# A change to a kernel

A Trainium2 kernel in Tile for eight cores. Each change is traced through the code before it is run; then its result is given, and at the end why.

## The inputs

From the reference program:

~~~python
kernel_name = 'mk_xattn_ffn_d1_seqx_r2_a8d380'
~~~

The reference program's inputs, by name, type and shape, before any split over the cores:

~~~text
x: bfloat16 [2, 1024, 2048]
ctx_4096: bfloat16 [2, 2048, 2048]
L0_xattn_x1_scale: bfloat16 [1]
L0_xattn_x1_zp: bfloat16 [1]
L0_xattn_x2_scale: bfloat16 [1]
L0_xattn_x2_zp: bfloat16 [1]
L0_ffn_gate: bfloat16 [8, 16]
L0_ffn_kernel: bfloat16 [2048, 2048]
L0_ffn_bias: bfloat16 [2048]
L0_ffn_lora_A: bfloat16 [16, 32, 2048]
L0_ffn_lora_B: bfloat16 [16, 2048, 32]
L0_ffn_lora_A_shared: bfloat16 [32, 2048]
L0_ffn_lora_B_shared: bfloat16 [2048, 32]
~~~

## The kernel

This version passes the check below.

~~~python
import concourse.bass as bass
from concourse import mybir
from concourse.libnrt import CoreAddress, logical_to_physical_core_id, get_dma_mask_from_physical
ALL = ("core_a", "core_b", "hbm")
F32 = mybir.dt.float32
F16 = mybir.dt.float16
BF16 = mybir.dt.bfloat16
OP = mybir.AluOpType
ACT = mybir.ActivationFunctionType
ENG = mybir.EngineType
PSUM = bass.MemoryType.PSUM
P = 128
D = 2048
KT = 16
NCH = 4
CH = 512
EPS = 1e-5
MAGIC = 1024.0
LAG = 1
NOUT = 14
def input_shard_spec():
    return {
        "x": ("core_a", ("core_b", "hbm"), None),
        "ctx_4096": ("core_a", None, None),
        "L0_ffn_lora_A": (None, None, ALL),
        "L0_ffn_lora_B": (None, ALL, None),
        "L0_ffn_lora_A_shared": (None, ALL),
        "L0_ffn_lora_B_shared": (ALL, None),
    }
def kernel(tc, ins, outs):
    nc = tc.nc
    x = ins["x"][:, :, :].rearrange("b (m p) d -> (b m) p d", p=P)
    ctx = ins["ctx_4096"][:, :, :].rearrange("b (k p) d -> (b k) p d", p=P)
    w = ins["L0_ffn_kernel"][:, :].rearrange("(k p) (n c) -> n p k c", p=P, c=CH)
    out = outs[0][:, :, :].rearrange("b s d -> (b s) d").rearrange("(r m p) d -> m p r d", m=2, p=P)
    is0 = nc.sync.partition_id() == 0
    groups = [list(range(8))]
    with (
        tc.tile_pool(name="const", bufs=1) as cst,
        tc.tile_pool(name="main", bufs=1) as big,
        tc.tile_pool(name="acc", bufs=6, space=PSUM) as accp,
        tc.tile_pool(name="tp", bufs=2, space=PSUM) as tpp,
        tc.manual_schedule(engines={ENG.PE, ENG.DVE, ENG.Activation, ENG.SP, ENG.Pool}),
    ):
        V, S, G, T = nc.vector, nc.scalar, nc.gpsimd, nc.tensor
        off = 0
        def at(shape, dt, name):
            nonlocal off
            n = {F32: 4, F16: 2, BF16: 2}[dt]
            for s in shape[1:]:
                n *= s
            t = big.tile(shape, dt, name=name, offset=off)
            off += (n + 31) // 32 * 32
            return t
        q2 = [at([P, D], F16, f"q2_{k}") for k in range(KT)]
        w_sb = [at([P, KT, CH], BF16, f"w_{n}") for n in range(NCH)]
        minoff = off
        qns = [at([P, D], F16, f"qn_{m}") for m in range(2)]
        q1t = at([P, KT, 2 * P], F16, "q1t")
        xs = [at([P, D], BF16, f"x_{m}") for m in range(2)]
        x1 = [at([P, D], F32, f"x1_{m}") for m in range(2)]
        hoff = off
        h = [at([P, D], BF16, f"h_{m}") for m in range(2)]
        ht = at([P, KT, 2 * P], BF16, "ht")
        off = hoff
        la = at([P, 4, 256], BF16, "la")
        gm = at([P, 4, 8, 32], BF16, "gm")
        lb = at([P, 1024], BF16, "lb")
        sbt = at([P, 8, 8, 8], BF16, "sbt")
        off = 0
        recv = at([P, 7, 2, D], BF16, "recv")
        off = minoff
        mine = [at([P, D], BF16, f"mine_{m}") for m in range(2)]
        def c_(shape, dt, name):
            return cst.tile(shape, dt, name=name)
        scrow = c_([1, 4], BF16, "scrow")
        gT = c_([16, 8], BF16, "gT")
        las = c_([32, 256], BF16, "las")
        lbs = c_([P, 2, 32], BF16, "lbs")
        aeff = c_([P, KT, 64], BF16, "aeff")
        baug = c_([65, D], BF16, "baug")
        for c0, c1 in ((0, 512), (512, 1024), (1024, 2048)):
            nc.sync.dma_start(out=xs[0][:, c0:c1], in_=x[0][:, c0:c1])
        for i, (q, k) in enumerate(((nc.scalar, "x1_scale"), (nc.scalar, "x1_zp"), (G, "x2_scale"), (G, "x2_zp"))):
            k = "L0_xattn_" + k
            q.dma_start(out=scrow[:, i : i + 1], in_=ins[k][:].unsqueeze(0))
        G.dma_start(out=gT[:], in_=ins["L0_ffn_gate"][:, :].rearrange("g n -> n g"))
        nc.sync.dma_start(out=q2[0][:].bitcast(BF16), in_=ctx[0])
        nc.sync.dma_start(out=xs[1][:], in_=x[1])
        nc.sync.dma_start(out=q2[1][:].bitcast(BF16), in_=ctx[1])
        nc.sync.dma_start(out=la[:], in_=ins["L0_ffn_lora_A"][:, :, :].rearrange("(c j) r i -> (j r) c i", c=4))
        nc.sync.dma_start(out=lb[:], in_=ins["L0_ffn_lora_B"][:, :, :].rearrange("n (oh ol) r -> (n oh) (ol r)", oh=8))
        nc.sync.dma_start(out=las[:], in_=ins["L0_ffn_lora_A_shared"][:, :])
        nc.sync.dma_start(out=lbs[:], in_=ins["L0_ffn_lora_B_shared"][:, :].rearrange("(t p) r -> p t r", p=P))
        for k in range(2, KT):
            nc.sync.dma_start(out=q2[k][:].bitcast(BF16), in_=ctx[k])
            if k == 4:
                nc.sync.dma_start(out=baug[64:65, :], in_=ins["L0_ffn_bias"][:].unsqueeze(0))
        for n in range(NCH):
            for q in range(4):
                nc.sync.dma_start(out=w_sb[n][:, 4 * q : 4 * q + 4, :], in_=w[n][:, 4 * q : 4 * q + 4, :])
        ones1 = c_([1, P], BF16, "ones1")
        G.memset(ones1[:], 1.0)
        idb = c_([P, P], BF16, "idb")
        id16 = c_([P, P], F16, "id16")
        for t in (idb, id16):
            G.memset(t[:], 1.0)
            G.affine_select(out=t[:], in_=t[:], compare_op=OP.is_equal, fill=0.0, base=0, pattern=[[-1, P]], channel_multiplier=1)
        ea = c_([16, 4, P], BF16, "ea")
        eav = ea[:].rearrange("n c p -> n (c p)")
        G.memset(eav, 1.0)
        G.affine_select(out=eav, in_=eav, compare_op=OP.is_ge, fill=0.0, base=0, pattern=[[1, 512]], channel_multiplier=-32)
        G.affine_select(out=eav, in_=eav, compare_op=OP.is_ge, fill=0.0, base=31, pattern=[[-1, 512]], channel_multiplier=32)
        eb = c_([16, P], BF16, "eb")
        G.memset(eb[:], 1.0)
        G.affine_select(out=eb[:], in_=eb[:], compare_op=OP.is_ge, fill=0.0, base=0, pattern=[[1, P]], channel_multiplier=-8)
        G.affine_select(out=eb[:], in_=eb[:], compare_op=OP.is_ge, fill=0.0, base=7, pattern=[[-1, P]], channel_multiplier=8)
        epst = c_([P, 1], F32, "epst")
        V.memset(epst[:], EPS)
        magt = c_([P, 1], F32, "magt")
        V.memset(magt[:], MAGIC)
        axt = [c_([65, P], BF16, f"axt{m}") for m in range(2)]
        for m in range(2):
            V.memset(axt[m][64:65, :], 1.0)
        dmy = c_([P, 1], F32, "dmy")
        S.activation(dmy[:], epst[:], ACT.Sqrt)
        d32f = c_([P, 32], F32, "d32f")
        d8f = c_([P, 8], F32, "d8f")
        i8 = c_([32, 8, 32], BF16, "i8")
        G.tensor_copy(i8[:], idb[0:32, 0:32].unsqueeze(1).broadcast_to([32, 8, 32]))
        psc = tpp.tile([P, 4], F32, name="tp")
        T.matmul(psc[:], ones1[:], scrow[:], start=True, stop=True)
        sf = c_([P, 4], F32, "sf")
        inv = c_([P, 4], F32, "inv")
        o12 = c_([P, 4], F32, "o12")
        inv1, inv2 = inv[:, 0:1], inv[:, 2:3]
        o1, o2 = o12[:, 1:2], o12[:, 3:4]
        def bn(st, src, n):
            V.bn_stats(st[:, n, :], src[:, n * CH : (n + 1) * CH])
        def stats(st, m, pre, between=None, scale=1.0, bias=None):
            mv = c_([P, 2], F32, f"{pre}mv{m}")
            V.bn_aggr(mv[:], st[:].rearrange("p n s -> p (n s)"))
            sd = c_([P, 1], F32, f"{pre}sd{m}")
            S.activation(sd[:], mv[:, 1:2], ACT.Sqrt, bias=epst[:] if bias is None else bias, scale=scale)
            if between:
                between()
            rstd = c_([P, 1], F32, f"{pre}rs{m}")
            V.reciprocal(rstd[:], sd[:])
            return mv, rstd
        a_st = [c_([P, NCH, 6], F32, f"ast{m}") for m in range(2)]
        b_st = [c_([P, NCH, 6], F32, f"bst{m}") for m in range(2)]
        bn(a_st[0], xs[0], 0)
        bn(a_st[0], xs[0], 1)
        V.reduce_sum(d32f[:], idb[:].rearrange("p (j r) -> p r j", r=32), axis=mybir.AxisListType.X)
        V.reduce_sum(d8f[:], idb[:].rearrange("p (j o) -> p o j", o=8), axis=mybir.AxisListType.X)
        bn(a_st[0], xs[0], 2)
        S.copy(sf[:], psc[:])
        S.activation(o12[:], psc[:], ACT.Identity, bias=magt[:])
        ssq = c_([P, 2], F32, "ssq")
        S.activation(ssq[:, 0:1], psc[:, 0:1], ACT.Square)
        S.activation(ssq[:, 1:2], psc[:, 0:1], ACT.Square, scale=EPS**0.5)
        bn(a_st[0], xs[0], 3)
        ss = c_([P, 1], F32, "ss")
        no1 = c_([P, 1], F32, "no1")
        nso2 = c_([P, 1], F32, "nso2")
        nD_o1 = c_([P, 1], F32, "nD_o1")
        G.tensor_scalar(no1[:], o1, -1.0, None, OP.mult)
        G.tensor_tensor(ss[:], sf[:, 0:1], sf[:, 2:3], OP.mult)
        G.tensor_scalar(nD_o1[:], o1, -float(D), None, OP.mult)
        G.tensor_scalar(nso2[:], o2, ss[:], -1.0, OP.mult, OP.mult)
        warm = accp.tile([P, P], F32, name="acc")
        def warm_up(n):
            for _ in range(n):
                T.matmul(warm[:], idb[:], idb[:], start=True, stop=True)
        warm_up(26)
        gmb = c_([P, 8, 8], BF16, "gmb")
        rep = c_([P, 5, 8], F32, "rep")
        def gate_mats():
            psr = tpp.tile([P, 5, 8], F32, name="tp")
            for c in range(4):
                T.matmul(psr[:, c, :], ea[:, c, :], gT[:], start=True, stop=True)
            T.matmul(psr[:, 4, :], eb[:], gT[:], start=True, stop=True)
            S.copy(rep[:], psr[:])
            for c in range(4):
                G.tensor_tensor(gm[:, c], rep[:, c, :].unsqueeze(2).broadcast_to([P, 8, 32]), d32f[:].unsqueeze(1).broadcast_to([P, 8, 32]), OP.mult)
            G.tensor_tensor(gmb[:], rep[:, 4, :].unsqueeze(2).broadcast_to([P, 8, 8]), d8f[:].unsqueeze(1).broadcast_to([P, 8, 8]), OP.mult)
        H = D // 2
        rsums = [c_([P, 1], F32, f"rsum{m}") for m in range(2)]
        def clip(t):
            V.tensor_scalar(t, t, MAGIC, MAGIC + 255.0, OP.max, OP.min)
        def quant_x(m, mv, rstd):
            a = rstd
            nb = c_([P, 1], F32, f"qnb{m}")
            V.scalar_tensor_tensor(nb[:], mv[:, 0:1], a[:], o1, OP.mult, OP.subtract)
            h0, h1 = slice(0, H), slice(H, D)
            V.tensor_scalar(qns[m][:, h0], xs[m][:, h0], a[:], nb[:], OP.mult, OP.subtract)
            V.tensor_scalar(qns[m][:, h1], xs[m][:, h1], a[:], nb[:], OP.mult, OP.subtract)
            clip(qns[m][:, h0])
            clip(qns[m][:, h1])
        def xtrans(m, g, pool):
            tp = pool.tile([P, 4, P], F16, name="tp" if pool is tpp else "acc")
            for j in range(4):
                k = 4 * g + j
                T.transpose(tp[:, j, :], qns[m][:, k * P : (k + 1) * P], id16[:])
            return tp
        def xevac(m, g, tp, on_act):
            dst = q1t[:, 4 * g : 4 * g + 4, m * P : (m + 1) * P]
            if on_act:
                S.activation(dst, tp[:], ACT.Identity, bias=no1[:])
            else:
                V.tensor_scalar(dst, tp[:], o1, None, OP.subtract)
        def rowsum(m):
            S.activation(qns[m][:], qns[m][:], ACT.Copy, accum_out=rsums[m][:])
        def x1_init(m):
            ncor = c_([P, 1], F32, f"ncor{m}")
            G.tensor_scalar(ncor[:], rsums[m][:], nD_o1[:], nso2[:], OP.add, OP.mult)
            G.tensor_scalar(x1[m][:], xs[m][:], ncor[:], 1.0, OP.add, OP.mult)
        def quant_dve(k):
            V.tensor_scalar(q2[k][:], q2[k][:].bitcast(BF16), inv2, o2, OP.mult, OP.add)
        def quant_pool(k):
            G.tensor_scalar(q2[k][:], q2[k][:].bitcast(BF16), inv2, o2, OP.mult, OP.add)
        def quant_act(k):
            S.activation(q2[k][:], q2[k][:].bitcast(BF16), ACT.Identity, bias=o2, scale=inv2)
        acc0 = [accp.tile([P, CH], F32, name="acc") for n in range(NCH)]
        acc1 = {}
        def g1(ps, k, m, n):
            T.matmul(ps[:], q1t[:, k, m * P : (m + 1) * P], q2[k][:, n * CH : (n + 1) * CH], start=(k == 0), stop=(k == KT - 1))
        def g1row(k, m):
            for n in range(NCH if m == 0 else 2):
                g1(acc0[n] if m == 0 else acc1[n], k, m, n)
        def ctx0h1():
            gate_mats()
            V.reciprocal(inv[:], sf[:])
            V.tensor_scalar(q2[0][:, H:], q2[0][:, H:].bitcast(BF16), inv2, o2, OP.mult, OP.add)
        mv, rstd = stats(a_st[0], 0, "a", between=ctx0h1, scale=ssq[:, 0:1], bias=ssq[:, 1:2])
        S.activation(q2[0][:, :H], q2[0][:, :H].bitcast(BF16), ACT.Identity, bias=o2, scale=inv2)
        quant_x(0, mv, rstd)
        tps = [xtrans(0, g, tpp if g < 2 else accp) for g in range(4)]
        clip(q2[0][:, :H])
        xevac(0, 0, tps[0], True)
        clip(q2[0][:, H:])
        for g in range(1, 4):
            xevac(0, g, tps[g], True)
        quant_pool(1)
        g1row(0, 0)
        bn(a_st[1], xs[1], 0)
        bn(a_st[1], xs[1], 1)
        bn(a_st[1], xs[1], 2)
        bn(a_st[1], xs[1], 3)
        sa = c_([P, 8, 2, 64], BF16, "sa")
        sb = c_([64, 8, 256], BF16, "sb")
        psa = accp.tile([P, 2, 8, 32], F32, name="acc")
        psas = accp.tile([P, 2, 8, 32], F32, name="acc")
        psb = tpp.tile([P, 8, 8, 8], F32, name="tp")
        psbs = tpp.tile([32, 256], F32, name="tp")
        for it in range(2):
            for c in range(4):
                T.matmul(psa[:, it].rearrange("p g r -> p (g r)"), la[:, c, it * P : (it + 1) * P], gm[:, c].rearrange("p g r -> p (g r)"), start=(c == 0), stop=(c == 3))
        for ch in range(8):
            T.matmul(psb[:, ch].rearrange("p g o -> p (g o)"), lb[:, ch * P : (ch + 1) * P], gmb[:].rearrange("p g o -> p (g o)"), start=True, stop=True)
        for t in range(2):
            T.matmul(psbs[:, t * P : (t + 1) * P], lbs[:, t, :], idb[:], start=True, stop=True)
        for it in range(2):
            T.matmul(psas[:, it].rearrange("p g r -> p (g r)"), las[:, it * P : (it + 1) * P], i8[:].rearrange("q g r -> q (g r)"), start=True, stop=True)
        quant_pool(2)
        mv, rstd = stats(a_st[1], 1, "a", between=lambda: clip(q2[1][:]), scale=ssq[:, 0:1], bias=ssq[:, 1:2])
        S.copy(sbt[:], psb[:])
        S.copy(sb[32:64, 0, :], psbs[:])
        S.copy(sa[:, :, :, 0:32], psa[:].rearrange("p t g r -> p g t r"))
        S.copy(sa[:, :, :, 32:64], psas[:].rearrange("p t g r -> p g t r"))
        quant_x(1, mv, rstd)
        g1row(1, 0)
        sbv = sb[0:32].rearrange("r g (o c q) -> r c g o q", c=8, q=4)
        for q in range(4):
            G.tensor_copy(sbv[:, :, :, :, q], sbt[32 * q : 32 * q + 32])
        G.tensor_copy(sb[32:64, 1:8, :], sb[32:64, 0, :].unsqueeze(1).broadcast_to([32, 7, 256]))
        with tc.collective(replica_groups=groups, shared_outs=[aeff[:], baug[0:64, :]], sems=2) as cc:
            inc = cc.remote_dma_broadcast_einops(aeff[:].rearrange("p (s t) r -> p s (t r)", t=2), sa[:].rearrange("p g t r -> p g (t r)"), remote_sem=cc.sems[0], rearrange="R P S F -> S P R F")
            cc.wait_inc(cc.sems[0], inc, acquire=[aeff[:]])
            inc = cc.remote_dma_broadcast_einops(baug[0:64, :].rearrange("p (s f) -> p s f", s=8), sb[:], remote_sem=cc.sems[1], rearrange="R P S F -> S P R F")
            cc.wait_inc(cc.sems[1], inc, acquire=[baug[0:64, :]])
        tp0 = xtrans(1, 0, tpp)
        xevac(1, 0, tp0, True)
        tp1 = xtrans(1, 1, tpp)
        xevac(1, 1, tp1, False)
        acc1[0] = accp.tile([P, CH], F32, name="acc")
        acc1[1] = accp.tile([P, CH], F32, name="acc")
        g1row(0, 1)
        g1row(1, 1)
        clip(q2[2][:])
        tp0 = xtrans(1, 2, tpp)
        xevac(1, 2, tp0, True)
        tp1 = xtrans(1, 3, tpp)
        xevac(1, 3, tp1, False)
        quant_dve(3)
        m1k = 2
        for k in range(2, KT):
            if k > 3:
                if k % 2 == 0:
                    quant_act(k)
                else:
                    quant_dve(k)
            if k > 2:
                clip(q2[k][:])
            if k < NOUT:
                g1row(k, 0)
            if k < KT - 1:
                while m1k <= k * (KT - LAG) // KT:
                    g1row(m1k, 1)
                    m1k += 1
            if k == 8:
                rowsum(0)
                x1_init(0)
            if k == 12:
                rowsum(1)
                x1_init(1)
        for n in range(NCH):
            for k in range(NOUT, KT):
                g1(acc0[n], k, 0, n)
        def evac1(m, n, ps):
            sl = slice(n * CH, (n + 1) * CH)
            V.scalar_tensor_tensor(x1[m][:, sl], ps[:], ss[:], x1[m][:, sl], OP.mult, OP.add)
            bn(b_st[m], x1[m], n)
        def ln2(m):
            mv, rstd = stats(b_st[m], m, "b")
            nmr = c_([P, 1], F32, f"nmr{m}")
            V.scalar_tensor_tensor(nmr[:], mv[:, 0:1], -1.0, rstd[:], OP.mult, OP.mult)
            V.tensor_scalar(h[m][:, :H], x1[m][:, :H], mv[:, 0:1], rstd[:], OP.subtract, OP.mult)
            S.activation(h[m][:, H:], x1[m][:, H:], ACT.Identity, bias=nmr[:], scale=rstd[:])
        def htrans(m, g):
            tp = tpp.tile([P, 4, P], BF16, name="tp")
            for j in range(4):
                k = 4 * g + j
                T.transpose(tp[:, j, :], h[m][:, k * P : (k + 1) * P], idb[:])
            S.copy(ht[:, 4 * g : 4 * g + 4, m * P : (m + 1) * P], tp[:])
        def lora_a1(m):
            ps = tpp.tile([P, 64], F32, name="tp")
            for k in range(KT):
                T.matmul(ps[:], ht[:, k, m * P : (m + 1) * P], aeff[:, k, :], start=(k == 0), stop=(k == KT - 1))
            ax = c_([P, 64], BF16, f"ax{m}")
            S.copy(ax[:], ps[:])
            return ax
        def lora_a2(m, ax):
            tp = tpp.tile([64, P], BF16, name="tp")
            T.transpose(tp[:], ax[:], idb[:])
            V.tensor_copy(axt[m][0:64, :], tp[:])
        for n in range(NCH):
            evac1(0, n, acc0[n])
        ln2(0)
        for n in range(2):
            for k in range(m1k, KT):
                g1(acc1[n], k, 1, n)
            evac1(1, n, acc1[n])
        for n in range(2, 4):
            ps = accp.tile([P, CH], F32, name="acc")
            for k in range(KT):
                g1(ps, k, 1, n)
                if n == 3 and k % 4 == 2:
                    htrans(0, k // 4)
            evac1(1, n, ps)
        chunks = []
        def g2(m, c0, c1, hooks={}):
            n = c0 // CH
            ps = accp.tile([P, c1 - c0], F32, name="acc")
            lo, hi = c0 - n * CH, c1 - n * CH
            for k in range(KT):
                if k in hooks:
                    hooks[k]()
                T.matmul(ps[:], ht[:, k, m * P : (m + 1) * P], w_sb[n][:, k, lo:hi], start=(k == 0), stop=False)
            T.matmul(ps[:], axt[m][:], baug[:, c0:c1], start=False, stop=True)
            V.tensor_tensor(mine[m][:, c0:c1], ps[:], x1[m][:, c0:c1], OP.add)
            chunks.append((m, slice(c0, c1), 0, P))
        ax = lora_a1(0)
        ln2(1)
        g2(0, 0, 512, {12: lambda: lora_a2(0, ax)})
        g2(0, 512, 1024, {2: lambda: htrans(1, 0), 8: lambda: htrans(1, 1)})
        g2(0, 1024, 1536, {2: lambda: htrans(1, 2), 8: lambda: htrans(1, 3)})
        ax1 = lora_a1(1)
        g2(0, 1536, 2048, {6: lambda: lora_a2(1, ax1)})
        for c0 in range(0, D, 256):
            g2(1, c0, c0 + 256)
        m, sl, _, _ = chunks.pop()
        chunks += [(m, sl, 0, 64), (m, sl, 64, P)]
        with tc.collective(replica_groups=groups, shared_outs=[recv[:]], sems=len(chunks)) as cc:
            for arm in tc.SwitchCoreId([ENG.Pool], n=128):
                rank = arm.logical % 8
                base = arm.logical - rank
                tphys = logical_to_physical_core_id(base)
                tgt = CoreAddress.from_physical(tphys)
                if rank == 0:
                    cc.wait_entry_barrier(synchronizes=[recv[:]])
                    inc = 0
                    for r in range(1, 8):
                        inc += bin(get_dma_mask_from_physical(logical_to_physical_core_id(base + r), tphys)).count("1")
                    for i, (m, sl, p0, p1) in enumerate(chunks):
                        cc.wait_inc(cc.sems[i], inc, acquire=[recv[p0:p1, :, m, sl]])
                else:
                    mask = get_dma_mask_from_physical(arm.pa.phys, tphys)
                    for i, (m, sl, p0, p1) in enumerate(chunks):
                        cc.remote_dma(recv[p0:p1, rank - 1, m, sl], mine[m][p0:p1, sl], remote_sem=cc.sems[i], pid=tgt.pnc, routing_id=tgt.rid, dma_engine_mask=mask)
        for i, (m, sl, p0, p1) in enumerate(chunks):
            if p0 == 0:
                nc.sync.dma_start(out=out[m][:, 0, sl], in_=mine[m][:, sl], cond=is0)
            nc.sync.dma_start(out=out[m][p0:p1, 1:8, sl], in_=recv[p0:p1, :, m, sl], cond=is0)
~~~

## The check

Each version is built for the chip and then run in the instruction-level simulator with its race detector on. The run must end, and the outputs must be finite and agree with the reference within bounds. A version can fail by a data race, a semaphore race, a deadlock, NaN or inf, wrong values, a read of memory that it has not written, or a refusal by the build. The simulator fills memory that was never written with NaN and refuses most reads of bytes that still belong to an earlier tile. Tile gives a tile its slot at its first write; tiles of one tag take their slots in the order in which the code first writes them, while other ready work may be reordered; a deadlock over slots is found when the kernel is built. The race detector takes semaphore waits and drains, with what follows from them, as order. Queue order serves between TensorE's matmuls and transposes, except in the row-tile case below; on another engine it does not order a compute instruction's write after an earlier compute instruction's read, whatever the distance. It also counts as data races, when nothing orders them, two engines on one PSUM bank and 32-partition quadrant, reads included; two matmuls from different row tiles of one tiling mode into one bank and quadrant; and two Pool instructions in which different Q7 cores both read or both write the same 16 partitions, the cores being counted from each operand's start partition. A wait on an engine's compute instruction covers its earlier compute instructions. Most reads of SBUF or PSUM bytes last written under another tensor's name are refused, padding included.

## Change 1, to the kernel above

~~~diff
--- before.py
+++ after.py
@@ -181,6 +181,7 @@
                 T.matmul(psr[:, c, :], ea[:, c, :], gT[:], start=True, stop=True)
             T.matmul(psr[:, 4, :], eb[:], gT[:], start=True, stop=True)
             S.copy(rep[:], psr[:])
+            warm_up(18)
             for c in range(4):
                 G.tensor_tensor(gm[:, c], rep[:, c, :].unsqueeze(2).broadcast_to([P, 8, 32]), d32f[:].unsqueeze(1).broadcast_to([P, 8, 32]), OP.mult)
             G.tensor_tensor(gmb[:], rep[:, 4, :].unsqueeze(2).broadcast_to([P, 8, 8]), d8f[:].unsqueeze(1).broadcast_to([P, 8, 8]), OP.mult)
@@ -258,16 +259,16 @@
                 T.matmul(psa[:, it].rearrange("p g r -> p (g r)"), la[:, c, it * P : (it + 1) * P], gm[:, c].rearrange("p g r -> p (g r)"), start=(c == 0), stop=(c == 3))
         for ch in range(8):
             T.matmul(psb[:, ch].rearrange("p g o -> p (g o)"), lb[:, ch * P : (ch + 1) * P], gmb[:].rearrange("p g o -> p (g o)"), start=True, stop=True)
+        for it in range(2):
+            T.matmul(psas[:, it].rearrange("p g r -> p (g r)"), las[:, it * P : (it + 1) * P], i8[:].rearrange("q g r -> q (g r)"), start=True, stop=True)
         for t in range(2):
             T.matmul(psbs[:, t * P : (t + 1) * P], lbs[:, t, :], idb[:], start=True, stop=True)
-        for it in range(2):
-            T.matmul(psas[:, it].rearrange("p g r -> p (g r)"), las[:, it * P : (it + 1) * P], i8[:].rearrange("q g r -> q (g r)"), start=True, stop=True)
         quant_pool(2)
         mv, rstd = stats(a_st[1], 1, "a", between=lambda: clip(q2[1][:]), scale=ssq[:, 0:1], bias=ssq[:, 1:2])
+        S.copy(sa[:, :, :, 0:32], psa[:].rearrange("p t g r -> p g t r"))
         S.copy(sbt[:], psb[:])
+        S.copy(sa[:, :, :, 32:64], psas[:].rearrange("p t g r -> p g t r"))
         S.copy(sb[32:64, 0, :], psbs[:])
-        S.copy(sa[:, :, :, 0:32], psa[:].rearrange("p t g r -> p g t r"))
-        S.copy(sa[:, :, :, 32:64], psas[:].rearrange("p t g r -> p g t r"))
         quant_x(1, mv, rstd)
         g1row(1, 0)
         sbv = sb[0:32].rearrange("r g (o c q) -> r c g o q", c=8, q=4)
@@ -283,16 +284,16 @@
         xevac(1, 0, tp0, True)
         tp1 = xtrans(1, 1, tpp)
         xevac(1, 1, tp1, False)
-        acc1[0] = accp.tile([P, CH], F32, name="acc")
-        acc1[1] = accp.tile([P, CH], F32, name="acc")
-        g1row(0, 1)
-        g1row(1, 1)
         clip(q2[2][:])
         tp0 = xtrans(1, 2, tpp)
         xevac(1, 2, tp0, True)
         tp1 = xtrans(1, 3, tpp)
         xevac(1, 3, tp1, False)
         quant_dve(3)
+        acc1[0] = accp.tile([P, CH], F32, name="acc")
+        acc1[1] = accp.tile([P, CH], F32, name="acc")
+        g1row(0, 1)
+        g1row(1, 1)
         m1k = 2
         for k in range(2, KT):
             if k > 3:
@@ -311,9 +312,8 @@
             if k == 8:
                 rowsum(0)
                 x1_init(0)
-            if k == 12:
-                rowsum(1)
-                x1_init(1)
+        rowsum(1)
+        x1_init(1)
         for n in range(NCH):
             for k in range(NOUT, KT):
                 g1(acc0[n], k, 0, n)
~~~

### Trace

1. The diff, hunk by hunk.
 - Hunk 1: `warm_up(18)` inside `gate_mats`, 18 more matmuls into `warm` (tag "acc", 6 slots, 512 B per partition of one bank).
 - Hunk 2a: the two `psas` matmuls move ahead of the two `psbs` matmuls. `psas` has tag "acc", `psbs` tag "tp".
 - Hunk 2b: the four ScalarE copies become psa, psb, psas, psbs.
 - Hunk 3: the `acc1` tiles and `g1row(0, 1)`, `g1row(1, 1)` move after `quant_dve(3)`.
 - Hunk 4: `rowsum(1)`, `x1_init(1)` move from k == 12 to after the k loop. They touch qns[1], rsums[1], x1[1].

2. Is `warm` still alive at the new writes? Before `gate_mats` runs, `acc0 = [accp.tile(...)...]` has been called, but a slot comes at first write. `gate_mats` is reached through `between=ctx0h1` in the first `stats` call. The "acc" writes run: warm (26, then 18), tps[2], tps[3], acc0[0..3] in `g1row(0, 0)`. That is 7 tiles for 6 slots, so acc0[3] takes warm's slot after the last of the 44 matmuls, all already issued on TensorE. No later call to `warm_up` exists. The name is bound before `gate_mats` is called.

3. Do the new matmuls disturb `psr`? They write warm's bank, while `S.copy(rep[:], psr[:])` reads a "tp" bank. Six "acc" and two "tp" banks make eight, so the banks are distinct. The operand `idb` was finished on GpSimd before the first 26. Each matmul has start=True with K=128, so no row-tile conflict arises within warm, and nothing reads warm.

4. Slots after hunk 2a. Next "acc" writes: psa, then psas, into the slots of tps[2] and tps[3]. Their evacuations `xevac(0, g, tps[g], True)` for g = 2, 3 precede on ScalarE. "tp" writes remain psc, psr, tps[0], tps[1], psb, psbs. Each tag keeps its order, since only two different tags swap places.

5. Accumulation bits in `psas`: 2·8·32·4 = 2048 B, one bank. it=0 and it=1 each write 256 columns with start=True. The second clears the first's bits but not its data, as the Trainium skill's PSUM page says, and neither half accumulates afterwards. Both come from partitions 0-31 of `las` and `i8`, one row tile. `psbs` writes another bank, so K=32 beside K=128 meets no shared bank.

6. Can the ScalarE reordering form a cycle? All four sources are produced by TensorE before `g1row(1, 0)`. psa needs gm from GpSimd, which needs `rep`, an earlier ScalarE copy. psb needs gmb likewise. psas needs i8 and las; psbs needs lbs and idb. None waits on a ScalarE copy of this group. `sa[..., 0:32]` and `sa[..., 32:64]` are disjoint, and the broadcast still comes after both. `sb[32:64, 0, :]` is still written before GpSimd copies it.

7. Hunk 3, slots. "tp" runs psb, psbs, (1,0), (1,1), (1,2), (1,3). Transpose (1,2) waits for `xevac(1, 0)` on ScalarE, and (1,3) for `xevac(1, 1)` on VectorE. Does VectorE block before that? Between them sits `clip(q2[2][:])`, waiting on `quant_pool(2)` on GpSimd, issued before the collective. `quant_dve(3)` needs only its context DMA. Nothing there needs acc1.

8. acc1[0] and acc1[1] take the slots of psa and psas, whose ScalarE copies were issued earlier. Live "acc" tiles: acc0 four plus two, six. `g1row(0, 1)` reads q1t columns 128-255 for k=0, filled by `xevac(1, 0)`; k=1 belongs to the same group. With `m1k = 2` still after them, group m=1 runs k = 0, 1, 2 in order: start=True stays first. At k=2, 2·15//16 = 1 adds none; k=3 gives 2; k=14 gives 13; k=15 is skipped; the tail runs 14, 15.

9. Hunk 4: `rowsum(1)` rewrites qns[1] in place, and the last transposes of it were long before. mine[1] occupies qns[1]'s bytes but is first written in the m=1 `g2` calls. Is x1[1] ready for `evac1(1, 0, ...)`? That VectorE read follows `x1_init(1)` in the code, so Tile inserts a wait. The ScalarE → GpSimd chain needs xs[1], rsums[1], nD_o1 and nso2, all earlier. acc0's release depends on `evac1(0, n)`, which uses x1[0], initialised at k == 8.

10. Does the later x1 initialisation create a loop? GpSimd's `x1_init(1)` waits for ScalarE's `rowsum(1)`, which follows `quant_act(14)`. That waits only for its DMA and earlier ScalarE work. TensorE is not upstream except through finished matmuls and transposes. It closes.

11. The riskiest new access is the late write to `warm` after the acc0 tiles are declared; `g1row(0, 0)`, where acc0 is first written, comes later, so warm's slot is not yet handed on. No traced place fails, and the forecast is a pass.

Verdict before the run: it passes the check (chance of passing: 94 in 100).

### Result

The version passed the check.

## Why change 1 passed

A near version read memory that it had not written, or went out of bounds:

~~~text
concourse.bass_interp.WorkerFailure: Worker process crashed during simulation: 1 (exit code 1), 3 (exit code 1), 5 (exit code 1), 6 (exit code 1)
Worker 1 raised RuntimeError: Attempt to read data for sbuf tensor sa_372 (id: 82) accessed memory that's partially uninitialized
(The other workers' errors are in this exception's `raised`, and on stderr.)
~~~

From that version to this one:

~~~diff
--- before.py
+++ after.py
@@ -260,13 +260,14 @@
         for ch in range(8):
             T.matmul(psb[:, ch].rearrange("p g o -> p (g o)"), lb[:, ch * P : (ch + 1) * P], gmb[:].rearrange("p g o -> p (g o)"), start=True, stop=True)
+        for it in range(2):
+            T.matmul(psas[:, it].rearrange("p g r -> p (g r)"), las[:, it * P : (it + 1) * P], i8[:].rearrange("q g r -> q (g r)"), start=True, stop=True)
         for t in range(2):
             T.matmul(psbs[:, t * P : (t + 1) * P], lbs[:, t, :], idb[:], start=True, stop=True)
-        for it in range(2):
-            T.matmul(psas[:, it].rearrange("p g r -> p (g r)"), las[:, it * P : (it + 1) * P], i8[:].rearrange("q g r -> q (g r)"), start=True, stop=True)
         quant_pool(2)
         mv, rstd = stats(a_st[1], 1, "a", between=lambda: clip(q2[1][:]), scale=ssq[:, 0:1], bias=ssq[:, 1:2])
+        S.copy(sa[:, :, :, 0:32], psa[:].rearrange("p t g r -> p g t r"))
         S.copy(sbt[:], psb[:])
+        S.copy(sa[:, :, :, 32:64], psas[:].rearrange("p t g r -> p g t r"))
         S.copy(sb[32:64, 0, :], psbs[:])
-        S.copy(sa[:, :, :, 0:32], psa[:].rearrange("p t g r -> p g t r"))
         quant_x(1, mv, rstd)
         g1row(1, 0)
@@ -282,5 +283,4 @@
         tp0 = xtrans(1, 0, tpp)
         xevac(1, 0, tp0, True)
-        S.copy(sa[:, :, :, 32:64], psas[:].rearrange("p t g r -> p g t r"))
         tp1 = xtrans(1, 1, tpp)
         xevac(1, 1, tp1, False)
@@ -313,7 +313,6 @@
                 rowsum(0)
                 x1_init(0)
-            if k == 12:
-                rowsum(1)
-                x1_init(1)
+        rowsum(1)
+        x1_init(1)
         for n in range(NCH):
             for k in range(NOUT, KT):
~~~

The place most easily broken is the source of the first broadcast. `cc.remote_dma_broadcast_einops(aeff[:]..., sa[:]...)` reads the whole of `sa`, shape `[P, 8, 2, 64]`, 1024 elements per partition. `S.copy(sa[:, :, :, 0:32], ...)` fills 512 of them and `S.copy(sa[:, :, :, 32:64], ...)` the other 512. In this version both stand before the `with tc.collective(...)` block, so each is an earlier write on which the broadcast depends.

The near version has the second copy after `xevac(1, 0, tp0, True)`, past that block. A dependency runs from a write to a later read in the code, so nothing could make the broadcast wait for a write not yet traced. Its message says that a read of `sa_372` met partially uninitialized memory. It does not name the reading instruction, but the broadcast is the only reader of `sa` in the code, so the read is the broadcast's. The rule that memory must be written before it is read comes from the check.

The swapped `psas` and `psbs` matmuls have different tags, "acc" and "tp", so neither tag's first-write order changes. The extra `warm` writes precede the first write of `acc0`, and the deferred `g1row` calls still run k = 0, 1 before `m1k = 2`.

On a chip. No chip run of this version is shown, and a pass in the simulator leaves that open.

The trace in hindsight. Step 6 decided it: "the broadcast still comes after both". Step 11 ranks the `warm` writes as the riskiest access, while the near version's run points to the `sa` copy.

Step 7 is false in "`quant_dve(3)` needs only its context DMA": it also reads `inv2`, written by `V.reciprocal(inv[:], sf[:])`, and `o2`, written by ScalarE. Step 10 is false in "waits only for its DMA and earlier ScalarE work": `quant_act(14)` also reads `inv2`, a VectorE result. Both operands are long since written, so the conclusions stand.

The pass settles for the simulator that the moved `g1row` and `x1_init(1)` calls build without a slot deadlock.

To carry over. When copies that fill parts of a broadcast's source tile are reordered or moved, check that every part is written, in code order, before the broadcast that reads the whole tile.
